# A change to a kernel

A Trainium2 kernel in raw Bass. Each change is traced through the code before it is run; then its result is given, and at the end why.

## The inputs

From the reference program:

~~~python
kernel_name = 'mk_cond_resid_d2_seqx_r4_60f772'
~~~

The reference program's inputs, by name, type and shape:

~~~text
x: float32 [4, 512, 512]
cond_2048: float32 [4, 512]
L0_cond_W_emb: float32 [512, 1024]
L0_cond_b_emb: float32 [1024]
L0_cond_g_norm: float32 [512]
L0_cond_W_qkv: float32 [512, 1536]
L0_cond_g_q: float32 [32]
L0_cond_g_k: float32 [32]
L0_cond_W_out: float32 [512, 512]
L1_cond_W_ih: float32 [512, 1536]
L1_cond_W_hh: float32 [512, 1536]
L1_cond_b_ih: float32 [1536]
L1_cond_b_hh: float32 [1536]
~~~

## The kernel

This version passes the check below. Parts that the changes do not touch are left out, as marked.

~~~python
from contextlib import ExitStack
import concourse.bass as bass
from concourse import mybir
ALU = mybir.AluOpType
ACT = mybir.ActivationFunctionType
F32 = mybir.dt.float32
F32R = mybir.dt.float32r
AX_X = mybir.AxisListType.X
P = 128
B, T, D = 4, 512, 512
HEADS = 16
DH = D // HEADS
KT = D // P
TT = T // P
G = HEADS // 4
EPS = 1e-6
BLK = P // B
QD = 32
N_TILES = G * TT
# ... lines 20 to 26 stand in the diff
        def sb(name, shape):
            return ctx.enter_context(nc.sbuf_tensor(name, shape, F32))
        def sem(name):
            return ctx.enter_context(nc.semaphore(name))
        wqkv = sb("wqkv", [P, KT, 3 * D])
# ... lines 32 to 38 stand in the diff
        condT = sb("condT", [P, KT, B])
        bembT = sb("bembT", [P, 2 * KT])
# ... lines 41 to 48 stand in the diff
        xr = sb("xr", [P, TT, D])
        xnT = sb("xnT", [P, KT, T])
        xT = sb("xT", [P, KT, T])
        ssq = sb("ssq", [P, TT])
        ms = sb("ms", [P, TT])
        half_neg = sb("half_neg", [P, 8])
        rstd = sb("rstd", [P, TT])
        sq = sb("sq", [P, 2, 2 * P])
        embT = sq[:, 0, :]
        qk_ss = sb("qk_ss", [P, 2, 8])
        qk_ms = sb("qk_ms", [P, 2, 8])
        qk_rs = sb("qk_rs", [P, 2, 8])
# ... lines 61 to 69 stand in the diff
        rexp = sb("rexp", [P, P])
        rT_sb = sb("rT_sb", [P, 2, T])
# ... lines 72 to 105 stand in the diff
            "ssq_done", "rstd_done", "modb_ready", "xr_ready", "xn_ps", "xnT_dve", "xnT_act", "x_ps",
            "xT_ready", "out_sent", "pool_waited",
# ... lines 108 to 119 stand in the diff
            nat = lambda w: w.rearrange("(k p) n -> p k n", p=P)
            sp.dma_start(xb[:], x[0].rearrange("(t p) f -> p t f", p=P)).then_inc(ld_x, 16)
            sp.dma_start(wemb, nat(W_emb)).then_inc(ld_emb, 16)
            sp.wait_ge(ld_emb, 16)
# ... lines 124 to 140 stand in the diff
                pool.wait_ge(semaphore, value)
                pool.sem_inc(s["pool_waited"], 1)
            nc.gpsimd.memset(ident[:], 0.0).then_inc(s["ident_zero"], 1)
            pool.wait_ge(s["ident_zero"], 1)
            nc.gpsimd.affine_select(out=ident[:], in_=ident[:], compare_op=ALU.not_equal, fill=1.0, base=0,
                                    pattern=[[-1, P]], channel_multiplier=1).then_inc(s["ident_ready"], 1)
            nc.gpsimd.memset(half_neg[:], -0.5).then_inc(s["half_ready"], 1)
            def rms_of_rows(batch):
                await_on_pool(s["ssq_done"], (batch + 1))
                nc.gpsimd.tensor_scalar(ms[:], ssq[:], D * EPS, None, ALU.add).then_inc(s["ms_done"], 1)
                await_on_pool(s["ms_done"], (batch + 1))
                nc.gpsimd.tensor_tensor(rstd[:], ms[:], half_neg[:, 0:TT], ALU.pow).then_inc(s["rstd_done"], 1)
            await_on_pool(s["half_ready"], 1)
# ... lines 154 to 162 stand in the diff
                    n1 = (b * N_TILES + (n + 1))
                    await_on_pool(s["ss_done"], n1)
                    nc.gpsimd.tensor_scalar(qk_ms[:, n % 2], qk_ss[:, n % 2], DH * EPS, None, ALU.add).then_inc(s["qkms_done"], 1)
                    await_on_pool(s["qkms_done"], n1)
                    nc.gpsimd.tensor_tensor(qk_rs[:, n % 2], qk_ms[:, n % 2], half_neg[:], ALU.pow).then_inc(s["qkrs_done"], 1)
                    await_on_pool(s["qkrs_done"], n1)
# ... lines 169 to 197 stand in the diff
                return nc.tensor.transpose(dst, src, ident[:])
            pe.wait_ge(ld_cond, 16 * (KT + 2))
            pe.wait_ge(ld_emb, 16)
            pe.wait_ge(s["pm_zero"], 1)
            for k in range(KT):
                for j in range(4):
                    last = nc.tensor.matmul(ps[QD * j:QD * j + B, PM, 0:2 * P], condT[:, k, :],
                                            wemb[:, k, :].rearrange("p (c j x) -> p c j x", c=2 * KT, j=4)[:, :, j, :],
                                            start=(k == 0), stop=(k == KT - 1), tile_position=(0, QD * j))
            last.then_inc(s["emb_done"], 1)
# ... lines 208 to 210 left out
            for b in range(B):
                for c in range(KT):
                    pe.wait_ge(s["x1_ready"], (b * KT + (c + 1)))
                    for t in range(TT):
                        if c == 0:
                            pe.wait_ge(s["xr_ready"], (b * TT + (t + 1)))
                        last = transpose(ps[:, SC[c], P * t:P * t + P], xr[:, t, P * c:P * c + P])
                    last.then_inc(s["xn_ps"], 1)
                for c in range(KT):
                    for t in range(TT):
                        last = transpose(ps[:, X_BANKS[c], P * t:P * t + P], xb[:, t, P * c:P * c + P])
                    last.then_inc(s["x_ps"], 1)
                pe.wait_ge(ld_wqkv, 16)
                def transpose_stack(qk, i, bank):
                    for hh in range(4):
                        last = nc.tensor.transpose(ps[:, bank, P * hh:P * hh + P].bitcast(F32R),
                                                   split[:, qk, hh].rearrange("p c d -> p (c d)"), ident_r[:])
                    last.then_inc(s[("tq_done", "tk_done")[qk]], 1)
                for slot in range(N_SLOTS):
# ... lines 230 to 263 left out
                    if 0 <= m - 1 < N_QUADS:
# ... lines 265 to 269 left out
                        for kc in range(TT):
                            for hh in range(4):
                                last = nc.tensor.matmul(
# ... lines 273 to 291 left out
                    for hh in range(4):
                        if 0 <= m < N_QUADS:
                            pe.wait_ge(s["exp_done"], (b * (4 * N_QUADS) + (4 * m + hh + 1)))
                            for kc in range(TT):
                                last = transpose(ps[:, SC[hh], P * kc:P * kc + P], probs[:, hh, P * kc:P * kc + P])
                            last.then_inc(s["pt_done"], 1)
# ... lines 298 to 310 left out
                pe.wait_ge(ld_wout, 16)
                pe.wait_ge(s["oT_ready"], (b * G + (G + 1)))
                for c in range(KT):
                    for k in range(KT):
                        last = nc.tensor.matmul(ps[:, SC[c], :], wout[:, k, P * c:P * c + P], oT[:, k, :],
                                                start=(k == 0), stop=(k == KT - 1))
# ... lines 317 to 388 stand in the diff
                act.dma_start(condT[:, k, :], cond[:, P * k:P * k + P].rearrange("b p -> p b"),
                             allow_slow_non_contiguous=True).then_inc(ld_cond, 16)
            act.dma_start(bembT[:], b_emb.rearrange("(k p) -> p k", p=P), allow_slow_non_contiguous=True).then_inc(ld_cond, 16)
            act.dma_start(gnT[:], g_norm.rearrange("(k p) -> p k", p=P), allow_slow_non_contiguous=True).then_inc(ld_cond, 16)
            for hh in range(4):
                act.dma_start(g_row[:, 0, hh, :], g_q.partition_broadcast(P)).then_inc(ld_g, 16)
                act.dma_start(g_row[:, 1, hh, :], g_k.partition_broadcast(P)).then_inc(ld_g, 16)
            def sum_squares():
                for t in range(TT):
                    last = nc.scalar.activation(xr[:, t, :], xb[:, t, :], ACT.Square, accum_out=ssq[:, t:t + 1])
                last.then_inc(s["ssq_done"], 1)
            act.wait_ge(ld_x, 16)
            sum_squares()
            act.wait_ge(ld_g, 128)
            nc.scalar.mul(g_row[:, 1], g_row[:, 1], DH ** 0.5).then_inc(s["gk_ready"], 1)
            for b in range(B):
                act.wait_ge(s["modb_ready"], (b + 1))
                for c in (1, 3):
                    act.wait_ge(s["xn_ps"], (b * KT + (c + 1)))
                    nc.scalar.activation(xnT[:, c, :], ps[:, SC[c], :], ACT.Identity, bias=mod_b[:, KT + c:KT + c + 1],
                                         scale=mod_b[:, c:c + 1]).then_inc(s["xnT_act"], 1)
# ... lines 410 to 414 left out
                for slot in range(N_SLOTS):
# ... lines 416 to 423 left out
                    def evacuate_stack(qk, i, bank):
                        g, t = divmod(i, TT)
                        act.wait_ge(s[("tq_done", "tk_done")[qk]], (b * N_TILES + (i + 1)))
                        nc.scalar.activation(stacks[:, g % 2, qk, :, P * t:P * t + P],
                                             ps[:, bank, :].rearrange("p (h t) -> p h t", h=4),
                                             ACT.Copy).then_inc(s[("qT_ready", "kT_ready")[qk]], 1)
# ... lines 430 to 434 left out
                    if 0 <= m - 1 < N_QUADS:
                        g, q = divmod(m - 1, TT)
                        act.wait_ge(s["rtr_done"], (b * N_QUADS + m))
                        nc.scalar.activation(rT_sb[:, g % 2, P * q:P * q + P], ps[:, PJ[slot % 2], 3 * P:4 * P],
                                             ACT.Copy).then_inc(s["r_ready"], 1)
                    if 0 <= m < N_QUADS:
                        for hh in range(4):
                            if hh == 2 and i < N_TILES:
                                evacuate_stack(1, i, PM)
                            act.wait_ge(s["max_done"], (b * (4 * N_QUADS) + (4 * m + hh + 1)))
                            nc.scalar.activation(probs[:, hh, :], ps[:, SC[hh], :], ACT.Exp,
                                                 bias=negmax[:, m % 2, hh:hh + 1],
                                                 accum_out=sums[:, m % 2, hh:hh + 1]).then_inc(s["exp_done"], 1)
                        for hh in (2, 3):
# ... lines 449 to 488 stand in the diff
                dve.wait_ge(s["rstd_done"], (batch + 1))
                for t in range(TT):
                    nc.vector.tensor_scalar(xr[:, t, :], xb[:, t, :], rstd[:, t:t + 1], None, ALU.mult).then_inc(s["xr_ready"], 1)
            nc.vector.memset(ps[:, PM, :], 0.0).then_inc(s["pm_zero"], 1)
            dve.wait_ge(s["ident_ready"], 1)
            nc.vector.tensor_copy(ident_r[:], ident[:]).then_inc(s["identr_ready"], 1)
            dve.wait_ge(ld_cond, 16 * (KT + 2))
            nc.vector.tensor_scalar_add(bembT[:, 0:KT], bembT[:, 0:KT], 1.0).then_inc(s["bemb1"], 1)
            nc.vector.tensor_scalar_mul(gnT[:], gnT[:], D ** 0.5).then_inc(s["gn_ready"], 1)
            over_rms(0)
# ... lines 499 to 503 left out
            for c in range(KT):
                nc.vector.tensor_scalar(mod_all[:, :, c], embT[:, QD * c:QD * c + B], bembT[:, c:c + 1], gnT[:, c:c + 1],
                                        ALU.add, ALU.mult)
                last = nc.vector.tensor_scalar(mod_all[:, :, KT + c], embT[:, QD * (KT + c):QD * (KT + c) + B],
# ... lines 508 to 510 left out
            for b in range(B):
# ... lines 512 to 534 left out
                for slot in range(N_SLOTS):
# ... lines 536 to 542 left out
                    if 0 <= m < N_QUADS:
                        for hh in range(4):
                            dve.wait_ge(s["s_done"], (b * (4 * N_QUADS) + (4 * m + hh + 1)))
                            nc.vector.reduce_max(negmax[:, m % 2, hh:hh + 1], ps[:, SC[hh], :], AX_X,
                                                 negate=True).then_inc(s["max_done"], 1)
                        for hh in (0, 1):
                            dve.wait_ge(s["pt_done"], (b * (4 * N_QUADS) + (4 * m + hh + 1)))
                            nc.vector.tensor_copy(probsT[:, hh, :, :].rearrange("p k q -> p (k q)"),
                                                  ps[:, SC[hh], :]).then_inc(s["ptev_dve"], 1)
                        dve.wait_ge(s["exp_done"], (b * (4 * N_QUADS) + (4 * m + 4)))
# ... lines 553 to 555 left out
                    if 0 <= m < N_QUADS:
                        dve.wait_ge(s["recip_done"], (b * N_QUADS + (m + 1)))
                        if m > 0:
                            dve.wait_ge(s["rtr_done"], (b * N_QUADS + m))
                        nc.vector.tensor_copy(rexp[:].rearrange("p (h d) -> p h d", d=DH),
                                              recip[:].unsqueeze(2).broadcast_to([P, 4, DH])).then_inc(s["rexp_done"], 1)
                    if 0 <= m - 1 < N_QUADS and (m - 1) % TT == TT - 1:
# ... lines 563 to 629 stand in the diff
    import numpy as _np
    import concourse.bacc as _bacc
    from concourse import mybir as _mybir
# ... lines 633 to 635 left out
    for name in _INS:
        a = _np.ascontiguousarray(inputs[name])
        arrays[f"in_{name}"] = a
        args.append(nc.dram_tensor(f"in_{name}", a.shape, _mybir.dt.from_np(a.dtype), kind="ExternalInput").ap())
    args.append(nc.dram_tensor("out_0", (B, T, D), F32, kind="ExternalOutput").ap())
# ... lines 641 to 643 left out
~~~

## The check

Each version is built for the chip and then run in the instruction-level simulator with its race detector on. The run must end, and the outputs must be finite and agree with the reference within bounds. A version can fail by a data race, a semaphore race, a deadlock, NaN or inf, wrong values, a read of memory that it has not written, or a refusal by the build. The simulator fills memory that was never written with NaN and refuses most reads of bytes that still belong to an earlier tile. The race detector takes semaphore waits and drains, with what follows from them, as order. Queue order serves between TensorE's matmuls and transposes, except in the row-tile case below; on another engine it does not order a compute instruction's write after an earlier compute instruction's read, whatever the distance. It also counts as data races, when nothing orders them, two engines on one PSUM bank and 32-partition quadrant, reads included; two matmuls from different row tiles of one tiling mode into one bank and quadrant; and two Pool instructions in which different Q7 cores both read or both write the same 16 partitions, the cores being counted from each operand's start partition. A wait on an engine's compute instruction covers its earlier compute instructions. Most reads of SBUF or PSUM bytes last written under another tensor's name are refused, padding included.

## Change 1, to the kernel above

~~~diff
--- before.py
+++ after.py
@@ -20,7 +20,13 @@
 N_QUADS = G * TT
 LAG = 6
 N_SLOTS = N_QUADS + LAG + 1
-OUT_STEP = BLK - 1
+N_BLK = T // BLK
+RING = 36
+HIST = 16
+ENTRY = 3 * 17
+GCOL = 3 * P
+CAND = 3 * P // 2
+ADD = 8
 def attention_gru_kernel(nc, x, cond, W_emb, b_emb, g_norm, W_qkv, g_q, g_k, W_out,
                          W_ih, W_hh, b_ih, b_hh, out):
     with ExitStack() as ctx:
@@ -32,7 +38,6 @@
         whh = wqkv
         wout = sb("wout", [P, KT, D])
         wih = sb("wih", [P, KT, 3 * D])
-        stacks = ctx.enter_context(nc.sbuf_tensor("stacks", [P, 2, 2, 4, T], F32R))
         ident = sb("ident", [P, P])
         ident_r = ctx.enter_context(nc.sbuf_tensor("ident_r", [P, P], F32R))
         g_row = sb("g_row", [P, 2, 4, DH])
@@ -41,8 +46,8 @@
         gnT = sb("gnT", [P, KT])
         mod_all = sb("mod_all", [P, B, 2 * KT])
         mod_b = sb("mod_b", [P, 2 * KT])
-        brz = sb("brz", [P, 2 * D])
-        binT = sb("binT", [P, KT])
+        b_in = sb("b_in", [P, GCOL])
+        b_hid = sb("b_hid", [P, GCOL])
         x1T = sb("x1T", [P, KT, B, T])
         wemb = x1T[:].rearrange("p k b t -> p (k b t)")[:, 0:KT * 2 * D].rearrange("p (k n) -> p k n", k=KT)
         xb = sb("xb", [P, TT, D])
@@ -61,9 +66,6 @@
         qn = sb("qn", [P, 2, 2 * P])
         norm_qk = sb("norm_qk", [P, 2, 2 * P])
         split = ctx.enter_context(nc.sbuf_tensor("split", [P, 2, 4, 4, DH], F32R))
-        v_sb = sb("v_sb", [P, G, TT, P])
-        probs = sb("probs", [P, 4, T])
-        probsT = sb("probsT", [P, 4, TT, P])
         negmax = sb("negmax", [P, 2, 4])
         sums = sb("sums", [P, 2, 4])
         recip = sb("recip", [P, 4])
@@ -72,34 +74,32 @@
         oT = sb("oT", [P, G, T])
         xr_flat = xr[:].rearrange("p a b -> p (a b)")
         xb_flat = xb[:].rearrange("p a b -> p (a b)")
-        gi = xr_flat[:, 0:3 * D]
-        brz2 = gi[:, 0:2 * D]
-        x1_blk = xb_flat[:, 0:D].rearrange("p (c r) -> p c r", c=KT)
-        out_blk = xb_flat[:, D:2 * D].rearrange("p (u r) -> p u r", r=BLK)
-        out_full = xb_flat[:, 2 * D:3 * D]
-        out_rows = xr_flat[:, 3 * D:4 * D]
-        gi_nT = xb_flat[:, 3 * D:4 * D].rearrange("p (t u) -> p t u", t=BLK)
-        state = sb("state", [P, 2, KT * B])
-        qT = sb("qT", [P, P])
+        gi_main = xr_flat[:, 0:B * GCOL].rearrange("p (b n) -> p b n", b=B)
+        gi_cand = oT[:].rearrange("p g t -> p (g t)")[:, 0:B * CAND].rearrange("p (b n) -> p b n", b=B)
+        out_rows = xb_flat[:, 0:D]
+        hist = xb_flat[:, D:D + HIST * ENTRY].rearrange("p (t e s) -> p t e s", e=17, s=3)
+        hist_flat = xb_flat[:, D:D + HIST * ENTRY]
         gate_cols = lambda ap, g, j: ap.rearrange("p (g c j x) -> p g c j x", c=KT, j=4, x=QD)[:, g, :, j, :]
-        t_r = sb("t_r", [P, 16])
-        t_z = sb("t_z", [P, 16])
-        n_new = sb("n_new", [P, 16])
-        w_n = sb("w_n", [P, 16])
-        n_plus_h = sb("n_plus_h", [P, 16])
-        h_minus_n = sb("h_minus_n", [P, 16])
-        z_part = sb("z_part", [P, 16])
-        wait_mark = sb("wait_mark", [P, 1])
+        rT = sb("rT", [P, P])
+        znT = sb("znT", [P, 2, P])
+        r_pair = sb("r_pair", [P, 16, 2])
+        v_pair = sb("v_pair", [P, 16, 2])
+        t_z = sb("t_z", [P, 2, 8])
+        half_pos = sb("half_pos", [P, 1])
+        z_trip = sb("z_trip", [P, 16, 3])
+        with ExitStack() as attention_only:
+            stacks = attention_only.enter_context(nc.sbuf_tensor("stacks", [P, 2, 2, 4, T], F32R))
+            probs = attention_only.enter_context(nc.sbuf_tensor("probs", [P, 4, T], F32))
+            probsT = attention_only.enter_context(nc.sbuf_tensor("probsT", [P, 4, TT, P], F32))
+            v_sb = attention_only.enter_context(nc.sbuf_tensor("v_sb", [P, G, TT, P], F32))
+        seeds = sb("seeds", [P, RING, GCOL])
         ps = ctx.enter_context(nc.psum_tensor("ps", [P, 8, 512], F32))
         SC, PO, PJ, PM = (0, 1, 2, 3), 4, (5, 6), 7
         pj = lambda n: SC[n] if n < 4 else PJ[n % 2]
         X_BANKS = (PO, PJ[0], PJ[1], PM)
-        RQ, Z, RV, ZT, GR, GZ, GN, PH = range(8)
-        rT_ps = ps[:, RV, 0:P]
-        v_ps = ps[:, RV, P:P + 16]
-        zT_ps = ps[:, ZT, 0:P]
-        (ld_cond, ld_emb, ld_wqkv, ld_wout, ld_wih, ld_whh, ld_bias, ld_bias2, ld_x, ld_g, st_out) = (
-            sem(n) for n in ("ld_cond", "ld_emb", "ld_wqkv", "ld_wout", "ld_wih", "ld_whh", "ld_bias", "ld_bias2",
+        GI_BANKS, ROW_BANK = (6, 7), 6
+        (ld_cond, ld_emb, ld_wqkv, ld_wout, ld_wih, ld_whh, ld_bias, ld_gi, ld_x, ld_g, st_out) = (
+            sem(n) for n in ("ld_cond", "ld_emb", "ld_wqkv", "ld_wout", "ld_wih", "ld_whh", "ld_bias", "ld_gi",
                              "ld_x", "ld_g", "st_out"))
         s = {n: sem(n) for n in (
             "ident_zero", "ident_ready", "identr_ready", "emb_done", "bemb1", "gn_ready", "pm_zero", "embT_done", "mod_ready", "gk_ready",
@@ -108,12 +108,27 @@
             "proj_done", "sq_done", "ss_done", "recip_done", "half_ready", "norm_done", "high_done", "split_ready", "ms_done", "qkms_done", "qkrs_done", "qn_done", "tq_done", "tk_done", "qT_ready", "kT_ready",
             "s_done", "max_done", "exp_done", "pt_done", "ptev_dve", "ptev_act",
             "rexp_done", "rtr_done", "r_ready", "pv_done", "oT_ready", "ox_ready", "y_done", "x1_ready",
-            "brz_ready",  "x1blk_ready", "gi_done", "gi_ready", "gin_ready", "inject_done",
-            "outblk_done", "outT_done", "outrow_ready", "outfull_ready",
-            "rq_done", "z_done", "rT_done", "qT_done", "zT_done",  "w_done", "v_done",
-            "sd_done", "zp_done", "h_ready", "tr_done", "tz_done", "n_done")}
-        b4 = lambda ap: ap.rearrange("p (c b) -> p c b", b=B)
-        from_block = lambda ap: ap.rearrange("p (c r) -> p c r", r=QD)[:, :, 0:B]
+            "bias_ready", "hid_n_ready", "pairs_ready", "banks_open", "gi_done", "gi_evac", "seeded", "h_a", "h_b",
+            "r_sum", "zna_sum", "znb_sum", "rT_ready", "znaT_ready", "znbT_ready", "tr_done", "r_ready_gru", "va_done", "vb_done",
+            "tza_done", "tzb_done", "za_done", "zb_done", "na_done", "nb_done", "out_added", "rows_ps", "rows_ready")}
+        def step_banks(step):
+            first = 3 * (step % 2)
+            return first, first + 1, first + 2
+        def seed_parts(block_no):
+            first, parts, done = block_no * BLK % RING, [], 0
+            while done < BLK:
+                count = min(BLK - done, RING - (first + done) % RING)
+                parts.append(((first + done) % RING, done, count))
+                done += count
+            return parts
+        def gi_landed(block_no):
+            return 16 * sum(4 * B * 2 * len(seed_parts(n)) for n in range(block_no + 1))
+        def elements(step, half):
+            first = step % HIST * ENTRY + 3 + 24 * half
+            return hist_flat[:, first:first + 24]
+        def next_elements(step, half):
+            first = (step + 1) % HIST * ENTRY + 3 + 24 * half - 1
+            return hist_flat[:, first:first + 24]
         block = ctx.enter_context(nc.Block())
         @block.sync
         def _(sp):
@@ -124,17 +139,35 @@
             sp.dma_start(wqkv[:], nat(W_qkv)).then_inc(ld_wqkv, 16)
             for b in range(B):
                 sp.wait_ge(s["xT_ready"], (b * KT + KT))
-                sp.dma_start(xb[:], x[bass.ds((b + 1) % B, 1), :, :].rearrange("o (t p) f -> p (o t) f", p=P)).then_inc(ld_x, 16)
-            sp.wait_ge(s["xr_ready"], (B + 1) * TT)
-            sp.dma_start(brz2, b_hh[0:2 * D].partition_broadcast(P)).then_inc(ld_bias2, 16)
-            sp.dma_start(gi[:, 2 * D:3 * D], b_hh[2 * D:3 * D].partition_broadcast(P)).then_inc(ld_bias2, 16)
-            for m in range(T // BLK):
-                sp.wait_ge(s["outrow_ready"], (m + 3))
+                if b < B - 1:
+                    sp.dma_start(xb[:], x[b + 1].rearrange("(t p) f -> p t f", p=P)).then_inc(ld_x, 16)
+            def send_gi(block_no, b):
+                for first, done, count in seed_parts(block_no):
+                    for j in range(4):
+                        rows = slice(QD * j + done, QD * j + done + count)
+                        hid, cand = QD * j + b, QD * j + 4 + b
+                        sp.dma_start(seeds[hid:hid + 1, first:first + count, :], gi_main[rows, b, :]).then_inc(ld_gi, 16)
+                        sp.dma_start(seeds[cand:cand + 1, first:first + count, CAND:GCOL],
+                                     gi_cand[rows, b, :]).then_inc(ld_gi, 16)
+            def send_rows(m):
+                sp.wait_ge(s["rows_ready"], KT * (m + 1))
                 for b in range(B):
-                    sp.dma_start(out[b, bass.ds(m * BLK, BLK), :], out_rows[BLK * b:BLK * b + BLK, :]).then_inc(st_out, 16)
-                sp.wait_ge(st_out, (m * (16 * B) + 16 * B))
-                sp.sem_inc(s["out_sent"], 1)
-            sp.wait_ge(st_out, 16 * B * T // BLK)
+                    sp.dma_start(out[b, m * BLK:m * BLK + BLK, :], out_rows[BLK * b:BLK * b + BLK, :]).then_inc(st_out, 16)
+            sp.wait_ge(s["pv_done"], B * N_QUADS)
+            sp.wait_ge(s["oT_ready"], B * G + 1)
+            for b in range(B):
+                sp.wait_ge(s["gi_evac"], 3 * (b + 1))
+                send_gi(0, b)
+            for m in range(N_BLK):
+                if m + 1 < N_BLK:
+                    sp.wait_ge(s["seeded"], (m + 2) * BLK - RING)
+                    for b in range(B):
+                        sp.wait_ge(s["gi_evac"], 3 * (B * (m + 1) + b + 1))
+                        send_gi(m + 1, b)
+                if m > 0:
+                    send_rows(m - 1)
+            send_rows(N_BLK - 1)
+            sp.wait_ge(st_out, 16 * B * N_BLK)
         @block.gpsimd
         def _(pool):
             def await_on_pool(semaphore, value):
@@ -154,9 +187,12 @@
             rms_of_rows(0)
             pool.dma_start(wout[:], W_out.rearrange("(k p) n -> p k n", p=P)).then_inc(ld_wout, 16)
             pool.dma_start(wih[:], W_ih.rearrange("(k p) n -> p k n", p=P)).then_inc(ld_wih, 16)
-            pool.dma_start(binT[:], b_ih[2 * D:3 * D].rearrange("(k p) -> p k", p=P),
-                           allow_slow_non_contiguous=True).then_inc(ld_bias, 16)
-            pool.dma_start(brz[:], b_ih[0:2 * D].partition_broadcast(P)).then_inc(ld_bias, 16)
+            for j in range(4):
+                quarter = slice(QD * j, QD * j + QD)
+                for tile, source in ((b_in, b_ih), (b_hid, b_hh)):
+                    pool.dma_start(tile[quarter, :].rearrange("p (n x) -> p n x", x=QD),
+                                   source.rearrange("(n j x) -> j n x", j=4, x=QD)[j].partition_broadcast(QD)
+                                   ).then_inc(ld_bias, 16)
             await_on_pool(s["gk_ready"], 1)
             for b in range(B):
                 for n in range(N_TILES):
@@ -169,29 +205,14 @@
                     nc.gpsimd.tensor_tensor(norm_qk[:, n % 2].rearrange("p (h d) -> p h d", d=DH),
                                             g_row[:].rearrange("p a h d -> p (a h) d"),
                                             qk_rs[:, n % 2, :].unsqueeze(2).broadcast_to([P, 8, DH]), ALU.mult).then_inc(s["norm_done"], 1)
-                rms_of_rows(b + 1)
+                if b < B - 1:
+                    rms_of_rows(b + 1)
                 await_on_pool(s["oT_ready"], (b * G + (G + 1)))
                 await_on_pool(s["xT_ready"], (b * KT + KT))
                 nc.gpsimd.tensor_tensor(xT[:].rearrange("p k t -> p (k t)"), xT[:].rearrange("p k t -> p (k t)"),
                                         oT[:].rearrange("p k t -> p (k t)"), ALU.add).then_inc(s["ox_ready"], 1)
             await_on_pool(s["proj_done"], B * N_TILES)
             pool.dma_start(whh[:], W_hh.rearrange("(k p) n -> p k n", p=P)).then_inc(ld_whh, 16)
-            def copy_x1(first):
-                nc.gpsimd.tensor_copy(x1_blk.rearrange("p c (b t) -> p (c b) t", b=B),
-                                      x1T[:].rearrange("p c b t -> p (c b) t")[:, :, bass.ds(first, BLK)]
-                                      ).then_inc(s["x1blk_ready"], 1)
-            for c in range(KT):
-                await_on_pool(s["x1_ready"], B * KT + c + 1)
-                first_copy = nc.gpsimd.tensor_copy(x1_blk[:, c, :].rearrange("p (b t) -> p b t", b=B), x1T[:, c, :, 0:BLK])
-            first_copy.then_inc(s["x1blk_ready"], 1)
-            await_on_pool(s["gi_done"], 1)
-            copy_x1(BLK)
-            for m in range(T // BLK):
-                await_on_pool(s["gi_done"], (m + 2))
-                copy_x1((m + 2) % (T // BLK) * BLK)
-                await_on_pool(s["outblk_done"], (m * BLK + BLK))
-                await_on_pool(s["outT_done"], (m + 1))
-                nc.gpsimd.tensor_copy(out_full, out_blk.rearrange("p u r -> p (u r)")).then_inc(s["outfull_ready"], 1)
         @block.tensor
         def _(pe):
             def transpose(dst, src):
@@ -317,72 +338,80 @@
                     last.then_inc(s["y_done"], 1)
             pe.wait_ge(ld_wih, 16)
             pe.wait_ge(ld_whh, 16)
-            WIDE = [(gate, lo, lo + 192, k) for gate in range(2) for lo in (0, 192) for k in range(KT)]
-            NARROW_RZ = [(gate, 384, D, k) for gate in range(2) for k in range(KT)]
-            N_GATE = [(2, P * c, P * c + P, k) for c in range(KT) for k in range(KT)]
-            narrow = NARROW_RZ + N_GATE
-            N_SINGLE = 2 * (BLK - 1 - len(WIDE)) - len(narrow)
-            PIECES_OF_STEP = ([[piece] for piece in WIDE]
-                              + [narrow[2 * i:2 * i + 2] for i in range((len(narrow) - N_SINGLE) // 2)]
-                              + [[piece] for piece in narrow[len(narrow) - N_SINGLE:]])
-            def gi_pieces(pieces):
-                for gate, lo, hi, k in pieces:
-                    weights = wih[:, k, D * gate + lo:D * gate + hi]
-                    lhsT, rhs = (weights, x1_blk[:, k, :]) if gate == 2 else (x1_blk[:, k, :], weights)
-                    last = nc.tensor.matmul(ps[:, (GR, GZ, GN)[gate], lo:hi], lhsT, rhs, start=(k == 0), stop=(k == KT - 1))
+            def gi_piece(k, gates, b, block_no, bank):
+                first, width = (0, 2 * P) if gates == GATES_RZ else (2 * P, P)
+                for j in range(4):
+                    last = nc.tensor.matmul(ps[QD * j:QD * j + QD, bank, first:first + width],
+                                            x1T[:, k, b, BLK * block_no:BLK * block_no + BLK],
+                                            gate_cols(wih[:, k, :], gates, j), start=(k == 0), stop=(k == KT - 1),
+                                            tile_position=(0, QD * j))
                 return last
-            def inject(bank, width, gates, u):
+            GATES_RZ, GATE_N = slice(0, 2), 2
+            PIECES = [[(k, GATES_RZ)] for k in range(KT)] + [[(0, GATE_N), (1, GATE_N)], [(2, GATE_N), (3, GATE_N)]]
+            def hidden_side(bank, gates, chunks, step, half):
+                for k in (2 * half, 2 * half + 1):
+                    first = step % HIST * ENTRY + 3 * (1 + B * k) + 1
+                    for j in range(4):
+                        weights = whh[:, k, :].rearrange("p (g c j x) -> p g c j x", c=KT, j=4, x=QD)[:, gates, chunks, j, :]
+                        last = nc.tensor.matmul(ps[QD * j:QD * j + B, bank, 0:P],
+                                                hist_flat[:, first:first + 3 * B - 2:3], weights,
+                                                start=False, stop=False, skip_group_check=True, tile_position=(0, QD * j))
+                return last
+            R_GATE, ZN_GATES = 0, slice(1, 3)
+            ALL_CHUNKS, CHUNKS_A, CHUNKS_B = slice(0, 4), slice(0, 2), slice(2, 4)
+            for bank in range(6):
                 for j in range(4):
-                    last = nc.tensor.matmul(ps[QD * j:QD * j + B, bank, 0:width], ident[:, u::BLK], gate_cols(gi, gates, j),
-                                            start=True, stop=False, tile_position=(0, QD * j))
+                    last = nc.tensor.matmul(ps[QD * j:QD * j + B, bank, 0:P], ident[:, 0:B], ident[:],
+                                            start=True, stop=True, tile_position=(0, QD * j))
+            last.then_inc(s["banks_open"], 1)
+            pe.wait_ge(s["x1_ready"], (B + 1) * KT)
+            for b in range(B):
+                if b >= 2:
+                    pe.wait_ge(s["gi_evac"], 3 * (b - 1))
+                for piece in PIECES:
+                    for k, gates in piece:
+                        last = gi_piece(k, gates, b, 0, GI_BANKS[b % 2])
+                last.then_inc(s["gi_done"], 1)
+            def rows_of_block(m, c):
+                for b in range(B):
+                    last = nc.tensor.matmul(ps[BLK * b:BLK * b + BLK, ROW_BANK, P * c:P * c + P],
+                                            x1T[:, c, b, BLK * m:BLK * m + BLK], ident[:], start=True, stop=True,
+                                            tile_position=(0, BLK * b))
                 return last
-            def add_hidden_side(bank, width, gates, prev):
-                for k in range(KT):
-                    for j in range(4):
-                        last = nc.tensor.matmul(ps[QD * j:QD * j + B, bank, 0:width], prev[:, B * k:B * k + B],
-                                                gate_cols(whh[:, k, :], gates, j), start=False, stop=(k == KT - 1),
-                                                tile_position=(0, QD * j))
-                return last
-            R_AND_N, Z_ONLY = slice(0, 3, 2), 1
-            def output_rows():
-                for c in range(KT):
-                    last = transpose(ps[:, PH, P * c:P * c + P], out_full[:, P * c:P * c + P])
-                return last
-            pe.wait_ge(s["x1blk_ready"], 1)
-            gi_pieces(WIDE + narrow).then_inc(s["gi_done"], 1)
-            pe.wait_ge(s["gi_ready"], 1)
-            pe.wait_ge(ld_bias2, 16 * 2)
-            pe.wait_ge(s["qT_done"], 1)
-            inject(RQ, 2 * P, R_AND_N, 0)
-            pe.wait_ge(s["zT_done"], 1)
-            inject(Z, P, Z_ONLY, 0).then_inc(s["inject_done"], 1)
-            for m in range(T // BLK):
-                for u in range(BLK):
-                    t1 = (m * BLK + (u + 1))
-                    t2 = (m * BLK + (u + 2))
-                    pe.wait_ge(s["h_ready"], t1)
-                    add_hidden_side(RQ, 2 * P, R_AND_N, state[:, (u - 1) % 2, :]).then_inc(s["rq_done"], 1)
-                    add_hidden_side(Z, P, Z_ONLY, state[:, (u - 1) % 2, :]).then_inc(s["z_done"], 1)
-                    if u == BLK - 1:
-                        pe.wait_ge(s["gi_ready"], (m + 2))
-                    pe.wait_ge(s["qT_done"], t2)
-                    inject(RQ, 2 * P, R_AND_N, (u + 1) % BLK)
-                    if u == 0:
-                        pe.wait_ge(s["x1blk_ready"], (m + 2))
-                        pe.wait_ge(s["gin_ready"], (m + 1))
-                    if u < BLK - 1:
-                        last = gi_pieces(PIECES_OF_STEP[u])
-                    if u == BLK - 2:
+            for step in range(T):
+                m, u = divmod(step, BLK)
+                r_bank, zna_bank, znb_bank = step_banks(step)
+                pe.wait_ge(s["seeded"], step + 1)
+                pe.wait_ge(s["h_a"], step + 1)
+                hidden_side(r_bank, R_GATE, ALL_CHUNKS, step, 0)
+                hidden_side(zna_bank, ZN_GATES, CHUNKS_A, step, 0)
+                pe.wait_ge(s["h_b"], step + 1)
+                hidden_side(r_bank, R_GATE, ALL_CHUNKS, step, 1).then_inc(s["r_sum"], 1)
+                hidden_side(zna_bank, ZN_GATES, CHUNKS_A, step, 1).then_inc(s["zna_sum"], 1)
+                hidden_side(znb_bank, ZN_GATES, CHUNKS_B, step, 0)
+                hidden_side(znb_bank, ZN_GATES, CHUNKS_B, step, 1).then_inc(s["znb_sum"], 1)
+                if m + 1 < N_BLK and u < 6 * B:
+                    b, i = divmod(u, 6)
+                    if i == 0:
+                        pe.wait_ge(s["gi_evac"], 3 * (B * (m + 1) + b - 1))
+                        if b == 0 and m >= 2:
+                            pe.wait_ge(s["rows_ready"], KT * (m - 1))
+                    for k, gates in PIECES[i]:
+                        last = gi_piece(k, gates, b, m + 1, GI_BANKS[b % 2])
+                    if i == 5:
                         last.then_inc(s["gi_done"], 1)
-                    pe.wait_ge(s["zT_done"], t2)
-                    inject(Z, P, Z_ONLY, (u + 1) % BLK).then_inc(s["inject_done"], 1)
-                    if u == OUT_STEP:
-                        pe.wait_ge(s["outfull_ready"], (m + 1))
-                        pe.wait_ge(s["outrow_ready"], (m + 1))
-                        output_rows().then_inc(s["outT_done"], 1)
-            pe.wait_ge(s["outfull_ready"], T // BLK + 1)
-            pe.wait_ge(s["outrow_ready"], T // BLK + 1)
-            output_rows().then_inc(s["outT_done"], 1)
+                if m > 0 and 24 <= u < 24 + KT:
+                    if u == 24:
+                        pe.wait_ge(s["out_added"], BLK // ADD * m)
+                        if m + 1 == N_BLK:
+                            pe.wait_ge(s["rows_ready"], KT * (m - 1))
+                        else:
+                            pe.wait_ge(s["gi_evac"], 3 * (B * (m + 1) + 3))
+                    rows_of_block(m - 1, u - 24).then_inc(s["rows_ps"], 1)
+            pe.wait_ge(s["out_added"], T // ADD)
+            pe.wait_ge(s["rows_ready"], KT * (N_BLK - 1))
+            for c in range(KT):
+                rows_of_block(N_BLK - 1, c).then_inc(s["rows_ps"], 1)
         @block.scalar
         def _(act):
             for k in range(KT):
@@ -449,40 +478,55 @@
                             act.wait_ge(s["pt_done"], (b * (4 * N_QUADS) + (4 * m + hh + 1)))
                             nc.scalar.activation(probsT[:, hh, :, :].rearrange("p k q -> p (k q)"), ps[:, SC[hh], :],
                                                  ACT.Copy).then_inc(s["ptev_act"], 1)
-                act.wait_ge(ld_x, (b * 16 + 32))
-                sum_squares()
-            act.wait_ge(ld_bias, 16 * 2)
-            def evacuate_gi_n():
-                for c in range(KT):
-                    last = nc.scalar.activation(gi_nT[:, :, B * c:B * c + B].rearrange("p t b -> p b t"),
-                                                ps[:, GN, P * c:P * c + P].rearrange("p (b t) -> p b t", b=B),
-                                                ACT.Identity, bias=binT[:, c:c + 1])
-                return last
-            def evacuate_rows():
-                return nc.scalar.activation(out_rows, ps[:, PH, :], ACT.Copy)
-            act.wait_ge(s["gi_done"], 1)
-            evacuate_gi_n().then_inc(s["gin_ready"], 1)
-            for m in range(T // BLK):
-                for u in range(BLK):
-                    t1 = (m * BLK + (u + 1))
-                    t2 = (m * BLK + (u + 2))
-                    act.wait_ge(s["rT_done"], t1)
-                    nc.scalar.activation(b4(t_r[:]), from_block(rT_ps), ACT.Tanh, scale=0.5).then_inc(s["tr_done"], 1)
-                    act.wait_ge(s["v_done"], t1)
-                    nc.scalar.activation(n_new[:], v_ps, ACT.Tanh).then_inc(s["n_done"], 1)
-                    act.wait_ge(s["zT_done"], t2)
-                    nc.scalar.activation(b4(t_z[:]), from_block(zT_ps), ACT.Tanh, scale=0.5).then_inc(s["tz_done"], 1)
-                act.wait_ge(s["gi_done"], (m + 2))
-                evacuate_gi_n().then_inc(s["gin_ready"], 1)
-                act.wait_ge(s["outT_done"], (m + 1))
-                act.wait_ge(s["out_sent"], (m + 1))
-                evacuate_rows().then_inc(s["outrow_ready"], 1)
-            act.wait_ge(s["outT_done"], T // BLK + 1)
-            act.wait_ge(s["out_sent"], T // BLK + 1)
-            evacuate_rows().then_inc(s["outrow_ready"], 1)
+                if b < B - 1:
+                    act.wait_ge(ld_x, (b * 16 + 32))
+                    sum_squares()
+            def seed(step):
+                nc.scalar.activation(ps[:, 3 * (step % 2):3 * (step % 2) + 3, 0:P],
+                                     seeds[:, step % RING, :].rearrange("p (u n) -> p u n", u=3),
+                                     ACT.Copy).then_inc(s["seeded"], 1)
+            def copy_rows(c):
+                nc.scalar.activation(out_rows[:, P * c:P * c + P], ps[:, ROW_BANK, P * c:P * c + P],
+                                     ACT.Copy).then_inc(s["rows_ready"], 1)
+            act.wait_ge(s["banks_open"], 1)
+            act.wait_ge(s["pairs_ready"], 1)
+            act.wait_ge(ld_gi, gi_landed(0))
+            seed(0)
+            seed(1)
+            for step in range(T):
+                m, u = divmod(step, BLK)
+                act.wait_ge(s["rT_ready"], step + 1)
+                nc.scalar.activation(r_pair[:, :, 1].rearrange("p (c b) -> p c b", b=B), rT[:].rearrange("p (c r) -> p c r", r=QD)[:, :, 0:B],
+                                     ACT.Tanh, scale=0.5).then_inc(s["tr_done"], 1)
+                act.wait_ge(s["tr_done"], step + 1)
+                nc.scalar.activation(r_pair[:, :, 1], r_pair[:, :, 1], ACT.Identity, bias=half_pos[:],
+                                     scale=0.5).then_inc(s["r_ready_gru"], 1)
+                for half, names in ((0, ("znaT_ready", "tza_done", "va_done", "na_done")),
+                                    (1, ("znbT_ready", "tzb_done", "vb_done", "nb_done"))):
+                    transposed, tz_name, v_name, n_name = names
+                    act.wait_ge(s[transposed], step + 1)
+                    nc.scalar.activation(t_z[:, half, :], znT[:, half, 0:16:2], ACT.Tanh, scale=0.5).then_inc(s[tz_name], 1)
+                    act.wait_ge(s[v_name], step + 1)
+                    nc.scalar.activation(elements(step, half).rearrange("p (e s) -> p e s", s=3)[:, :, 0:3:2],
+                                         v_pair[:, 8 * half:8 * half + 8, 1].unsqueeze(2).broadcast_to([P, 8, 2]),
+                                         ACT.Tanh).then_inc(s[n_name], 1)
+                if step + 2 < T:
+                    if (step + 2) % BLK == 0:
+                        act.wait_ge(ld_gi, gi_landed((step + 2) // BLK))
+                    seed(step + 2)
+                if m > 0 and u >= 28:
+                    c = u - 28
+                    if c == 0:
+                        act.wait_ge(st_out, 16 * B * (m - 1))
+                    act.wait_ge(s["rows_ps"], KT * (m - 1) + KT)
+                    copy_rows(c)
+            act.wait_ge(st_out, 16 * B * (N_BLK - 1))
+            for c in range(KT):
+                act.wait_ge(s["rows_ps"], KT * N_BLK)
+                copy_rows(c)
         @block.vector
         def _(dve):
-            prime = (("x1_ready", KT), ("oT_ready", 1), ("outrow_ready", 1), ("out_sent", 2))
+            prime = (("x1_ready", KT), ("oT_ready", 1))
             for name, count in prime:
                 dve.sem_inc(s[name], count)
             def over_rms(batch):
@@ -563,67 +607,111 @@
                         dve.wait_ge(s["pv_done"], (b * N_QUADS + m))
                         dve.wait_ge(s["r_ready"], (b * N_QUADS + m))
                         nc.vector.tensor_tensor(oT[:, (m - 1) // TT, :], ps[:, PO, :], rT_sb[:, (m - 1) // TT % 2, :], ALU.mult).then_inc(s["oT_ready"], 1)
-                over_rms(b + 1)
+                if b < B - 1:
+                    over_rms(b + 1)
                 dve.wait_ge(s["ox_ready"], (b + 1))
                 for c in range(KT):
                     dve.wait_ge(s["y_done"], (b * KT + (c + 1)))
                     nc.vector.tensor_tensor(x1T[:, c, bass.ds(b, 1), :], ps[:, SC[c]:SC[c] + 1, :], xT[:, c:c + 1, :],
                                             ALU.add).then_inc(s["x1_ready"], 1)
-            dve.wait_ge(s["x1_ready"], (B + 1) * KT)
-            dve.wait_ge(ld_bias, 16 * 2)
-            dve.wait_ge(ld_bias2, 16 * 2)
-            nc.vector.tensor_tensor(brz[:], brz[:], brz2, ALU.add).then_inc(s["brz_ready"], 1)
-            nc.vector.memset(ps[:, RQ, :], 0.0).then_inc(s["qT_done"], 1)
-            nc.vector.memset(out_full, 0.0).then_inc(s["outfull_ready"], 1)
-            nc.vector.memset(ps[:, Z, :], 0.0).then_inc(s["zT_done"], 1)
-            nc.vector.tensor_copy(state[:, 1, :], condT[:].rearrange("p k b -> p (k b)")).then_inc(s["h_ready"], 1)
-            dve.wait_ge(s["brz_ready"], 1)
-            def evacuate_gi_rz():
-                nc.vector.tensor_tensor(gi[:, 0:D], ps[:, GR, :], brz[:, 0:D], ALU.add)
-                return nc.vector.tensor_tensor(gi[:, D:2 * D], ps[:, GZ, :], brz[:, D:2 * D], ALU.add)
-            dve.wait_ge(s["gi_done"], 1)
-            evacuate_gi_rz().then_inc(s["gi_ready"], 1)
-            dve.wait_ge(s["h_ready"], 1)
-            for m in range(T // BLK):
-                for u in range(BLK):
-                    t1 = (m * BLK + (u + 1))
-                    t2 = (m * BLK + (u + 2))
-                    prev, new = state[:, (u - 1) % 2, :], state[:, u % 2, :]
-                    if u == BLK - 1:
-                        dve.wait_ge(s["inject_done"], t1)
-                        dve.wait_ge(s["gi_done"], (m + 2))
-                        evacuate_gi_rz().then_inc(s["gi_ready"], 1)
-                    dve.wait_ge(s["rq_done"], t1)
-                    nc.vector.transpose(rT_ps, ps[:, RQ, 0:P]).then_inc(s["rT_done"], 1)
-                    nc.vector.transpose(qT[:], ps[:, RQ, P:2 * P]).then_inc(s["qT_done"], 1)
-                    if u == 0:
-                        dve.wait_ge(s["gin_ready"], (m + 1))
-                    dve.wait_ge(s["tr_done"], t1)
-                    dve.wait_ge(s["qT_done"], t2)
-                    nc.vector.scalar_tensor_tensor(out=b4(w_n[:]), in0=b4(t_r[:]), scalar=1.0, in1=from_block(qT[:]),
-                                                   op0=ALU.add, op1=ALU.mult).then_inc(s["w_done"], 1)
-                    dve.wait_ge(s["w_done"], t1)
-                    nc.vector.scalar_tensor_tensor(out=v_ps, in0=w_n[:], scalar=0.5, in1=gi_nT[:, u, :],
-                                                   op0=ALU.mult, op1=ALU.add).then_inc(s["v_done"], 1)
-                    dve.wait_ge(s["z_done"], t1)
-                    nc.vector.transpose(zT_ps, ps[:, Z, 0:P]).then_inc(s["zT_done"], 1)
-                    dve.wait_ge(s["n_done"], t1)
-                    nc.vector.tensor_tensor(h_minus_n[:], prev, n_new[:], ALU.subtract)
-                    nc.vector.tensor_tensor(n_plus_h[:], n_new[:], prev, ALU.add).then_inc(s["sd_done"], 1)
-                    dve.wait_ge(s["sd_done"], t1)
-                    nc.vector.memset(wait_mark[:], 0.0)
-                    dve.wait_ge(s["tz_done"], t1)
-                    nc.vector.scalar_tensor_tensor(out=z_part[:], in0=h_minus_n[:], scalar=0.5, in1=t_z[:],
-                                                   op0=ALU.mult, op1=ALU.mult).then_inc(s["zp_done"], 1)
-                    dve.wait_ge(s["zp_done"], t1)
-                    nc.vector.scalar_tensor_tensor(out=new, in0=n_plus_h[:], scalar=0.5, in1=z_part[:],
-                                                   op0=ALU.mult, op1=ALU.add).then_inc(s["h_ready"], 1)
-                    dve.wait_ge(s["h_ready"], t2)
-                    if u == 0:
-                        dve.wait_ge(s["outfull_ready"], (m + 1))
-                    nc.vector.tensor_tensor(out_blk[:, :, u:u + 1], new.unsqueeze(2),
-                                            x1T[:].rearrange("p c b t -> p (c b) t")[:, :, bass.ds(m * BLK + u, 1)],
-                                            ALU.add).then_inc(s["outblk_done"], 1)
+            dve.wait_ge(ld_bias, 16 * 8)
+            nc.vector.tensor_tensor(b_in[:, 0:2 * P], b_in[:, 0:2 * P], b_hid[:, 0:2 * P], ALU.add).then_inc(s["bias_ready"], 1)
+            halves = lambda ap: ap.rearrange("p (h n) -> p h n", h=2)
+            gate_of_main = lambda b, g: gi_main[:, b, P:3 * P].rearrange("p (h g n) -> p h g n", h=2, g=2)[:, :, g, :]
+            for b in range(B):
+                nc.vector.tensor_copy(gate_of_main(b, 1), halves(b_hid[:, 2 * P:3 * P]))
+            nc.vector.memset(half_pos[:], 0.5)
+            nc.vector.memset(r_pair[:], 0.0)
+            nc.vector.memset(z_trip[:, :, 0], 0.0)
+            nc.vector.memset(hist_flat, 0.0).then_inc(s["hid_n_ready"], 1)
+            dve.wait_ge(s["hid_n_ready"], 1)
+            nc.vector.tensor_copy(hist[:, 0, 1:17, 1], condT[:].rearrange("p k b -> p (k b)"))
+            nc.vector.memset(z_trip[:, :, 1], -1.0).then_inc(s["pairs_ready"], 1)
+            dve.wait_ge(s["pairs_ready"], 1)
+            dve.sem_inc(s["h_a"], 1)
+            dve.sem_inc(s["h_b"], 1)
+            def evacuate_gi(b, part, bank):
+                psum = ps[:, bank, P * part:P * part + P]
+                bias = b_in[:, P * part:P * part + P]
+                if part == 0:
+                    op = nc.vector.tensor_tensor(gi_main[:, b, 0:P], psum, bias, ALU.add)
+                elif part == 1:
+                    op = nc.vector.tensor_tensor(gate_of_main(b, 0), halves(psum), halves(bias), ALU.add)
+                else:
+                    op = nc.vector.tensor_tensor(gi_cand[:, b, :].rearrange("p (k n) -> p k n", k=3)[:, 0::2, :],
+                                                 halves(psum), halves(bias), ALU.add)
+                op.then_inc(s["gi_evac"], 1)
+            def add_out(first):
+                at = first % HIST
+                entries = (at + 1) % HIST
+                x1_part = x1T[:].rearrange("p c b t -> p (c b) t")[:, :, first:first + ADD]
+                if entries + ADD <= HIST:
+                    pieces = ((0, ADD, entries),)
+                else:
+                    pieces = ((0, HIST - entries, entries), (HIST - entries, ADD, 0))
+                for lo, hi, entry in pieces:
+                    h_part = hist[:, entry:entry + hi - lo, 1:17, 1].rearrange("p t e -> p e t")
+                    last = nc.vector.tensor_tensor(x1_part[:, :, lo:hi], x1_part[:, :, lo:hi], h_part, ALU.add)
+                last.then_inc(s["out_added"], 1)
+            for b in range(B):
+                dve.wait_ge(s["gi_done"], b + 1)
+                for part in range(3):
+                    evacuate_gi(b, part, GI_BANKS[b % 2])
+            for step in range(T):
+                m, u = divmod(step, BLK)
+                r_bank, zna_bank, znb_bank = step_banks(step)
+                def transpose_zn(half, bank):
+                    return nc.vector.transpose(
+                        znT[:, half, :].rearrange("p (r k b s) -> p k r s b", r=4, k=4, b=B, s=2), ps[:, bank, 0:P])
+                def candidate(half):
+                    first = 16 * half
+                    return nc.vector.tensor_tensor_scan(
+                        v_pair[:].rearrange("p e s -> p (e s)")[:, first:first + 16],
+                        r_pair[:].rearrange("p e s -> p (e s)")[:, first:first + 16],
+                        znT[:, half, 16:32], 0.0, ALU.mult, ALU.add)
+                def z_gate(half):
+                    return nc.vector.tensor_scalar(z_trip[:, 8 * half:8 * half + 8, 2], t_z[:, half, :], 0.5, 0.5,
+                                                   ALU.mult, ALU.add)
+                def new_state(half):
+                    return nc.vector.tensor_tensor_scan(
+                        next_elements(step, half), z_trip[:].rearrange("p e s -> p (e s)")[:, 24 * half:24 * half + 24],
+                        elements(step, half), 0.0, ALU.mult, ALU.add)
+                dve.wait_ge(s["r_sum"], step + 1)
+                nc.vector.transpose(rT[:], ps[:, r_bank, 0:P]).then_inc(s["rT_ready"], 1)
+                dve.wait_ge(s["zna_sum"], step + 1)
+                transpose_zn(0, zna_bank).then_inc(s["znaT_ready"], 1)
+                dve.wait_ge(s["r_ready_gru"], step + 1)
+                dve.wait_ge(s["znaT_ready"], step + 1)
+                candidate(0).then_inc(s["va_done"], 1)
+                dve.wait_ge(s["tza_done"], step + 1)
+                z_gate(0).then_inc(s["za_done"], 1)
+                dve.wait_ge(s["za_done"], step + 1)
+                dve.wait_ge(s["na_done"], step + 1)
+                new_state(0).then_inc(s["h_a"], 1)
+                dve.wait_ge(s["znb_sum"], step + 1)
+                transpose_zn(1, znb_bank).then_inc(s["znbT_ready"], 1)
+                dve.wait_ge(s["znbT_ready"], step + 1)
+                candidate(1).then_inc(s["vb_done"], 1)
+                dve.wait_ge(s["tzb_done"], step + 1)
+                z_gate(1).then_inc(s["zb_done"], 1)
+                dve.wait_ge(s["zb_done"], step + 1)
+                dve.wait_ge(s["nb_done"], step + 1)
+                new_state(1).then_inc(s["h_b"], 1)
+                if m + 1 < N_BLK:
+                    for b in range(B):
+                        if 0 <= u - 6 * (b + 1) < 3:
+                            if u == 6 * (b + 1):
+                                dve.wait_ge(s["gi_done"], B * (m + 1) + b + 1)
+                                if b == 0:
+                                    dve.wait_ge(ld_gi, gi_landed(m))
+                            evacuate_gi(b, u - 6 * (b + 1), GI_BANKS[b % 2])
+                if step % ADD == 1 and step > ADD:
+                    dve.wait_ge(s["h_a"], step)
+                    dve.wait_ge(s["h_b"], step)
+                    add_out(step - 1 - ADD)
+            dve.wait_ge(s["h_a"], T + 1)
+            dve.wait_ge(s["h_b"], T + 1)
+            add_out(T - ADD)
 _INS = ["x", "cond_2048", "L0_cond_W_emb", "L0_cond_b_emb", "L0_cond_g_norm", "L0_cond_W_qkv", "L0_cond_g_q",
         "L0_cond_g_k", "L0_cond_W_out", "L1_cond_W_ih", "L1_cond_W_hh", "L1_cond_b_ih", "L1_cond_b_hh"]
 def kernel(**inputs):
~~~

### Trace

1. Hunks in order.
 - Constants: `OUT_STEP` goes; `N_BLK`=16, `RING`=36, `HIST`=16, `ENTRY`=51, `GCOL`=384, `CAND`=192, `ADD`=8 come.
 - Tensors: `stacks`, `v_sb`, `probs`, `probsT` move into `attention_only`, which closes before `seeds` is allocated; `brz`, `binT`, `state`, `qT` and others go; `b_in`, `b_hid`, `rT`, `znT`, `r_pair`, `v_pair`, `t_z`, `half_pos`, `z_trip`, `seeds` come.
 - Views: `gi_main` on `xr`, `gi_cand` on `oT`, `hist` and `out_rows` on `xb`.
 - PSUM: banks 0-5 as two sets of three per step, 6 and 7 for the input side, 6 also for output rows.
 - SP: sends gate rows into `seeds` by DMA, then output rows. Pool: bias loads; `copy_x1` removed.
 - PE: bank opening, `gi_piece`, `hidden_side`, `rows_of_block`. ACT: `seed`, tanh, `copy_rows`. DVE: memsets, evacuation, transposes, scans, `add_out`.

2. Does the space hold? Bytes per partition: `wqkv`, `wout`, `wih` make 57344; `x1T` 32768; `xb`, `xr`, `xnT`, `xT`, `oT` 40960; `sq`, `qn`, `norm_qk` 6144; `split` 4096; `rT_sb` 4096; `b_in` and `b_hid` 3072; `ident`, `ident_r`, `g_row`, `rexp`, `rT`, `znT` 4096; the small ones 1140. That is 153716. The attention tensors add 32768+8192+8192+8192 = 57344, giving 211060 against about 208 KiB. `seeds` is 36*384*4 = 55296 and reuses the closed 57344. The old layout comes to about 211140 by the same sum, so the new peak is slightly lower and fits, padding of small tensors being comparable.

3. Is the reuse of the attention bytes ordered? SP runs `sp.wait_ge(s["pv_done"], B * N_QUADS)` and `sp.wait_ge(s["oT_ready"], B * G + 1)` before any `send_gi`. The last `pv_done` comes from TensorE after its reads of `stacks`, of `probs` by the transposes, and of `probsT` and `v_sb`. The writers of those were waited for by TensorE through `exp_done` and its fellows (part of the PV wait lines is left out). `probs` is read by TensorE before the last PV. The overwrite is ordered as far as the printed lines show.

4. Which bytes of `seeds` are written? In `send_gi`, `hid, cand = QD * j + b, QD * j + 4 + b`. With j=0, b=0..3: partitions 0-3 get all 384 columns, `seeds[hid:hid + 1, first:first + count, :]`. Partitions 4-7 get only columns 192-383, `CAND:GCOL`. The same holds for 32, 64 and 96. Partitions 8-31 of each quadrant get nothing, and columns 0-191 of partitions 4-7 get nothing. For block 0, `seed_parts(0)` is `[(0, 0, 32)]`, slots 0-31; block 1 gives slots 32-35 and 0-27. No block changes the partitions.

5. Which bytes of `seeds` are read? `seed(step)` reads `seeds[:, step % RING, :].rearrange("p (u n) -> p u n", u=3)`: all 128 partitions and all 384 columns of the slot. For `seed(0)` that includes partition 8, column 0.

6. Does anything else fill those bytes under the name `seeds`? The new DVE memsets cover `half_pos`, `r_pair`, `z_trip[:, :, 0]`, `hist_flat` and `z_trip[:, :, 1]`. Pool's memsets are `ident` and `half_neg`. `seeds` is a new name, so the unchanged left-out lines cannot write it. There is no memset of `seeds`. Partition 8 therefore still holds bytes last written as `stacks` or its fellows (`evacuate_stack` writes `stacks[:, g % 2, qk, :, ...]` on all partitions). Those are finite and their results land in unused columns, so the numbers might be harmless; the check nevertheless refuses a read of bytes last written under another tensor's name.

7. Is `seed(0)` reached? ACT waits `banks_open` (18-odd lines of matmuls on `ident`, no other inputs), `pairs_ready` and `gi_landed(0)` = 16*4*4*2*1 = 512. SP issues 4*4*2 = 32 DMAs for block 0, each +16, total 512. `gi_evac` reaches 12 from three evacuations for each of four batches, with `gi_done` 1-4 from PE; PE's b=2 waits `gi_evac` 3, b=3 waits 6. No cycle stands before `seed(0)`.

8. Could the bank opening race or be refused earlier? `ps[QD * j:QD * j + B, bank, 0:P]` uses K=128, four column tiles, one row tile; output partitions match `tile_position`. Banks 0-3 were last read by DVE for `x1_ready` and by ACT. Before this PE waited on `oT_ready`, but `y_done` bank SC[3] may still be read by DVE's last `x1T` add when the opening matmul on bank 3 starts: `pe.wait_ge(s["x1_ready"], (B + 1) * KT)` stands after the opening, not before.

9. Does an earlier wait cover step 8? For b=3 PE issues the `y_done` matmuls for SC[0..3], then waits only `ld_wih` and `ld_whh`. `ld_whh` follows Pool's `proj_done` wait, long before. The openings write banks 0-3 while DVE reads `ps[:, SC[c]:SC[c] + 1, :]` for c=0..3. Lines between y and the wih wait are unchanged, and none prints a wait on `x1_ready`. The Trainium skill's PSUM page counts a TensorE write against a VectorE read in one bank and quadrant as a collision. So this is an unordered pair: DVE waits for `y_done` of bank c, and nothing makes PE's opening wait for DVE. The old code waited for `x1blk_ready` first, which followed `x1_ready`; that went with the removal.

10. Which is met first? The race on banks 0-3 comes before `seed(0)` in program time if the detector reports it at the access. Is it ordered by `last.then_inc(s["banks_open"], 1)` in some other way? That increment only tells ACT afterwards. The printed loop for y shows `last = nc.tensor.matmul(ps[:, SC[c], :], ...)` with any wait before the loop on `oT_ready` only. The DVE add of c=3 takes 512 fp32 elements at 1x, about half a microsecond, and the openings follow the y matmuls at once on TensorE, so bank 3 and probably bank 0 are touched while or before DVE reads: a first overwrite of 128 columns could even damage `x1T`.

11. Remaining places, briefly. `seed(step + 2)` follows `znb` transposes through `vb_done`, so it is ordered. `add_out` waits `h_a` and `h_b` at `step`. `gi_main` in `xr` is written after the last `xr` reads by TensorE, which precede `x1_ready`. `transpose_zn` has four free dims within a 4-D layout.

12. Weighing. Two faults stand: TensorE opens banks 0-3 without waiting for DVE's last reads of `y`, and `seed` reads 128 partitions of `seeds` of which 8-31 per quadrant were never written under that name. The race lies earlier in time, but rests on the detector's reporting. The refused read is certain on every schedule, stops the simulator at `seed(0)`, and needs no timing; a refused read is the forecast, with the bank race as the alternative.

Verdict before the run: it reads memory that it has not written, or goes out of bounds (chance of passing: 4 in 100).

### Result

The version failed with a data race.

~~~text
PsumBankConflict: PSUM bank conflict (core 0): PE WRITE(ps) and the earlier DVE READ(ps) both use PSUM bank 0, partitions 0-31, and nothing orders them: the earlier instruction is DVE instruction #966 and engine PE is only synchronized with DVE instructions through #965.
Prior Instruction I-44973 : DVE TensorTensor wait:S[y_done]>=13 out=[dt.float32@x1T_set+1536:[[8192, 128], [1, 512]]] in=[dt.float32@ps_set:[[4096, 128], [1, 512]], dt.float32@xT_set:[[2048, 128], [1, 512]]] op=AluOpType.add  update:S[x1_ready]++1
Current Instruction I-6184 :  PE Matmult wait:S[ld_whh]>=16 out=[dt.float32@ps_set:[[4096, 4], [1, 128]]] in=[dt.float32@ident_set:[[128, 128], [1, 128]], dt.float32@ident_set:[[128, 128], [1, 4]]] start_tensor_calc=True stop_tensor_calc=True tile_size=(128, 32) tile_position=(0, 0) 
~~~

## Trying a fix

Steps 8 and 9 found it: the `PE Matmult` opens bank 0 while DVE #966, the add after `y_done` 13, is unordered. The `x1_ready` wait must precede the opening. Step 6's unwritten `seeds` bytes are mended too, by a DVE memset that `gi_evac` and `pairs_ready` cover.

~~~diff
--- before.py
+++ after.py
@@ -360,4 +360,5 @@
             R_GATE, ZN_GATES = 0, slice(1, 3)
             ALL_CHUNKS, CHUNKS_A, CHUNKS_B = slice(0, 4), slice(0, 2), slice(2, 4)
+            pe.wait_ge(s["x1_ready"], (B + 1) * KT)
             for bank in range(6):
                 for j in range(4):
@@ -365,5 +366,4 @@
                                             start=True, stop=True, tile_position=(0, QD * j))
             last.then_inc(s["banks_open"], 1)
-            pe.wait_ge(s["x1_ready"], (B + 1) * KT)
             for b in range(B):
                 if b >= 2:
@@ -621,4 +621,5 @@
             for b in range(B):
                 nc.vector.tensor_copy(gate_of_main(b, 1), halves(b_hid[:, 2 * P:3 * P]))
+            nc.vector.memset(seeds[:], 0.0)
             nc.vector.memset(half_pos[:], 0.5)
             nc.vector.memset(r_pair[:], 0.0)
~~~

With `x1_ready` at 20, all sixteen adds have read banks 0-3 before the opening. The memset follows DVE's waits for `y_done`, so TensorE's attention reads are over; SP's first sends wait for `gi_evac`, and `seed(0)` for `pairs_ready`. No space or count changes. The risk is a further fault in the recurrence, which has not run yet: its strided `hist` accesses, the scans and the five-dimensional transpose output. The printed waits there look complete. Chance of passing: 70 in 100.

The patched version passed the check.

The run confirms that the patched version passes, not that it is right on a chip, where it was not run. Moving the wait cures the fault: TensorE now waits for all sixteen adds before it opens the banks. The `seeds` memset was tested only together with it: the first run ended before `seed(0)`, so neither the need for the memset nor its effect is proven alone. That the memset comes after the last writes of `v_sb`, `probs` and the other attention tensors rests partly on lines that are left out.

## Why change 1 failed

The rule that decides is in the stated check and in the Trainium skill's PSUM page: TensorE writing and VectorE reading one bank and quadrant together raises an error. Before the change the order came through Pool: `await_on_pool(s["x1_ready"], B * KT + c + 1)`, then `x1blk_ready`, which TensorE awaited. That chain went with `copy_x1`. TensorE's old first write to bank 0 after the y matmuls, `inject(RQ, 2 * P, R_AND_N, 0)`, also stood after `gi_ready` and `qT_done`, which DVE increments after its adds; those waits went too. A chip is exposed to that error or to overwritten y columns; whether the timing overlaps is not shown.

The trace in hindsight. Steps 8 to 10 found the real cause; step 12 ranked it wrongly. It set the race aside as resting "on the detector's reporting" and called the refused read "certain on every schedule". The detector goes by missing order, not by overlap in time, so the race needed no timing either. It is also met first: ACT executes `act.wait_ge(s["banks_open"], 1)` before `seed(0)`, and `banks_open` is incremented by the last of the opening matmuls.

Step 9 is wrong that `ld_whh` follows a wait "long before". Pool issues that DMA after the b=3 `ox_ready` instruction, so it is late; it still says nothing about the DVE reads. Step 10's claim that the openings follow "at once" therefore overlooks the `whh` load. Step 10 is also wrong that `oT_ready` is the only wait before the y loop: `pe.wait_ge(ld_wout, 16)` stands there too, though it does not order the DVE reads either. Step 7's "18-odd lines of matmuls" should be 6*4 = 24 matmuls.

The unwritten parts of `seeds` were not reached by the failing run. The patched version fills them before any read, so no run shows the refusal that step 12 forecast.

To carry over. When a removed block carried the wait that kept two engines apart on a PSUM bank and quadrant, check that the first new access there is still ordered after the other engine's last one, by a wait or by a chain of waits. Rank an unordered pair that comes earlier on the dependency chain above a later refused read, because the detector needs no overlap in time.
